# A change to a kernel

A Trainium2 kernel in Tile. Each change is traced through the code before it is run; then its result is given, and at the end why.

## The inputs

From the reference program:

~~~python
kernel_name = 'mk_cond_resid_d4_seqx_r4_9d0153'
~~~

The reference program's inputs, by name, type and shape:

~~~text
x: float32 [32, 64, 1024]
itok_B_78_3631: int32 [32]
itok_B_0_15: int32 [32]
itok_B_1_14: int32 [32]
itok_B_2_6: int32 [32]
L0_cond_log_dt: float32 [64]
L0_cond_C: float32 [64, 64, 2]
L0_cond_log_A_real: float32 [64, 64]
L0_cond_A_imag: float32 [64, 64]
L0_cond_D: float32 [64]
L1_cond_weight: float32 [16, 1024, 1024]
L2_cond_weight: float32 [16, 1024, 1024]
L3_cond_W_gate: float32 [2752, 1024]
L3_cond_W_up: float32 [2752, 1024]
L3_cond_W_down: float32 [1024, 2752]
L3_cond_A_gate: float32 [1, 16, 16, 1024]
L3_cond_B_gate: float32 [1, 16, 2752, 16]
L3_cond_A_up: float32 [1, 16, 16, 1024]
L3_cond_B_up: float32 [1, 16, 2752, 16]
L3_cond_A_down: float32 [1, 16, 16, 2752]
L3_cond_B_down: float32 [1, 16, 1024, 16]
~~~

## The kernel

This version passes the check below.

~~~python
import math
from contextlib import ExitStack
import concourse.bass as bass
import concourse.tile as tile
from concourse import mybir
from concourse._compat import with_exitstack
F32 = mybir.dt.float32
I32 = mybir.dt.int32
AF = mybir.ActivationFunctionType
ALU = mybir.AluOpType
SP = mybir.EngineType.SP
ACT = mybir.EngineType.Activation
P = 128
B, H, L = 32, 64, 1024
NS = 64
KT = L // P
NCK = 4
BC = B // NCK
TC = BC * H
F = 2752
FH = F // 2
FM = (FH + P - 1) // P
BLOCKS = ((0, 6), (6, FM))
MB = 6
SEG = 3
TH = TC // 2
KH = KT // 2
R = 16
NE = 16
NOTHER = BC * KT + BC // 2 + 1
AT_GATED, AT_DOWN = 4, 5
HG = 16
LQ = 32
KROW = P + L
TWO_PI = 2.0 * math.pi
MAGIC = 1.5 * 2.0**23
C1 = 6.28125
C2 = float(int((TWO_PI - C1) * 2.0**20) / 2.0**20)
C3 = TWO_PI - C1 - C2
LN2_HI = 0.693359375
LN2_LO = math.log(2.0) - LN2_HI
PI_IN = 3.1415925
CO_LVAL = 0
CO_PHI = CO_LVAL + 2 * LQ
CO_SGN = CO_PHI + 4
CO_POS = CO_SGN + 1
CO_R = CO_POS + KT
CO_OFF = CO_R + 1
CO_ID = CO_OFF + FM
CO_BM = CO_ID + P
CO_N = CO_BM + TC
@with_exitstack
def kernel_body(
    ctx: ExitStack,
    tc: tile.TileContext,
    consts: bass.AP,
    xt: bass.AP,
    xf: bass.AP,
    ssm: bass.AP,
    lens: bass.AP,
    ids: bass.AP,
    ids_lora: bass.AP,
    w1: bass.AP,
    w2: bass.AP,
    wg: bass.AP,
    wu: bass.AP,
    wd: bass.AP,
    ag: bass.AP,
    au: bass.AP,
    ad: bass.AP,
    bgu: bass.AP,
    bd: bass.AP,
    out: bass.AP,
):
    nc = tc.nc
    cpool = ctx.enter_context(tc.tile_pool(name="cpool", bufs=1))
    xpool = ctx.enter_context(tc.tile_pool(name="xpool", bufs=2))
    wpool = ctx.enter_context(tc.tile_pool(name="wpool", bufs=9))
    psum = ctx.enter_context(
        tc.tile_pool(name="psum", bufs=6, space=bass.MemoryType.PSUM)
    )
    dpool = ctx.enter_context(
        tc.tile_pool(name="dpool", bufs=1, space=bass.MemoryType.DRAM)
    )
    def ps_tile(name):
        return psum.tile([P, 512], F32, tag="ps", name=name)
    def acc_tile(name):
        return psum.tile([P, 512], F32, tag="acc", name=name, bufs=2)
    cst = cpool.tile([P, CO_N], F32, tag="cst", name="cst")
    nc.sync.dma_start(cst, consts)
    ident = cst[:, CO_ID : CO_ID + P]
    bmask = cst[:, CO_BM : CO_BM + TC]
    ids_sb = cpool.tile([1, 3 * B], I32, tag="ids", name="ids_sb")
    nc.sync.dma_start(ids_sb, ids)
    il = cpool.tile([P, NCK], I32, tag="il", name="il")
    nc.sync.dma_start(il, ids_lora)
    rowf = cpool.tile([P, NCK], F32, tag="rowf", name="rowf")
    nc.vector.tensor_scalar(
        rowf, il, float(R), cst[:, CO_R : CO_R + 1], ALU.mult, ALU.add
    )
    rows = cpool.tile([P, NCK, FM], I32, tag="rows", name="rows")
    for c in range(NCK):
        nc.vector.tensor_scalar(
            rows[:, c, :],
            cst[:, CO_OFF : CO_OFF + FM],
            rowf[:, c : c + 1],
            None,
            ALU.add,
        )
    def x_tile(pool, c, tag):
        return pool.tile([P, KT, TC], F32, tag=tag, name=f"x{c}")
    xs = [x_tile(xpool, c, "x") for c in range(2)]
    parked = []
    with tc.tile_pool(name="x2pool", bufs=1) as x2pool:
        late = [x_tile(x2pool, c, f"x{c}") for c in range(2, NCK)]
        convolution(tc, cst, xt, xf, ssm, lens, xs + late, ps_tile)
        for c, x_c in enumerate(late, 2):
            d = dpool.tile([P, KT, TC], F32, tag=f"xd{c}", name=f"xd{c}")
            nc.scalar.dma_start(d, x_c)
            parked.append(d)
    loads = []
    ypool = ctx.enter_context(tc.tile_pool(name="ypool", bufs=2))
    def adapter(w, layer, b0, done):
        c, lo = b0 // BC, (b0 % BC) * H
        es = []
        for b in (b0, b0 + 1):
            with ExitStack() as after:
                if len(loads) > 1:
                    after.enter_context(tc.issue_after(loads[-2]))
                es.append(
                    nc.values_load(
                        ids_sb[0:1, layer * B + b : layer * B + b + 1],
                        engines=[SP],
                        min_val=0,
                        max_val=NE - 1,
                    )
                )
        acc = [acc_tile(f"pa{layer}_{b0}_{i}") for i in range(2)]
        for kt in range(KT):
            if kt:
                yield
            wts = []
            for s, e in enumerate(es):
                wt = wpool.tile([P, L], F32, tag="w", name=f"wa{layer}_{b0 + s}_{kt}")
                load = nc.sync.dma_start(
                    wt, w[bass.ds(e, 1), kt].rearrange("e p f -> p (e f)")
                )
                wts.append(wt)
            for i in range(2):
                for s in range(2):
                    nc.tensor.matmul(
                        acc[i][s * H : (s + 1) * H, :],
                        xs[c][:, kt, lo + s * H : lo + (s + 1) * H],
                        wts[s][:, i * 512 : (i + 1) * 512],
                        start=(kt == 0),
                        stop=(kt == KT - 1),
                    )
        loads.append(load.ins)
        y = ypool.tile([P, L], F32, tag="y", name=f"y{layer}_{b0}")
        for i in range(2):
            nc.scalar.copy(y[:, i * 512 : (i + 1) * 512], acc[i])
        yield
        done.append((c, lo, y, f"{layer}_{b0}"))
    def residual(c, lo, y, name):
        for q in range(0, KT, 4):
            ps = ps_tile(f"py{name}_{q}").rearrange("p (k t) -> p k t", t=P)
            for i in range(4):
                nc.tensor.transpose(
                    ps[:, i, :], y[:, (q + i) * P : (q + i + 1) * P], ident
                )
            cols = xs[c][:, q : q + 4, lo : lo + P]
            nc.vector.tensor_add(cols, ps, cols)
    def adapters(c):
        first, second = [], []
        for i in range(BC // 2 + 1):
            if i < BC // 2:
                yield from adapter(w1, 0, c * BC + 2 * i, first)
            if i > 0:
                yield from adapter(w2, 1, c * BC + 2 * i - 2, second)
                if i < BC // 2:
                    residual(*first[i])
                residual(*second[i - 1])
                yield
            else:
                residual(*first[0])
                yield
    hpool = ctx.enter_context(tc.tile_pool(name="hpool", bufs=1))
    gpool = ctx.enter_context(tc.tile_pool(name="gpool", bufs=2))
    apool = ctx.enter_context(tc.tile_pool(name="apool", bufs=MB))
    def gather(table, c, piece, width, tag, name, bufs):
        t = gpool.tile([P, width], F32, tag=tag, name=name, bufs=bufs)
        nc.gpsimd.indirect_dma_start(
            out=t,
            out_offset=None,
            in_=table,
            in_offset=bass.IndirectOffsetOnAxis(
                ap=rows[:, c, piece : piece + 1], axis=0
            ),
        )
        return t
    cols = []
    def columns(table, c, n, name):
        raw = gpool.tile([P, BC, n, R], F32, tag="raw", name=f"raw_{name}", bufs=1)
        for b in range(BC):
            with ExitStack() as after:
                if len(cols) > 3:
                    after.enter_context(tc.issue_after(cols[-4]))
                e = nc.values_load(
                    ids_sb[0:1, 2 * B + c * BC + b : 2 * B + c * BC + b + 1],
                    engines=[ACT],
                    min_val=0,
                    max_val=NE - 1,
                )
            load = nc.scalar.dma_start(
                raw[:, b], table[bass.ds(e, 1)].rearrange("e p n r -> (e p) n r")
            )
            cols.append(load.ins)
        t = gpool.tile([P, n, BC, R], F32, tag="at", name=f"at_{name}", bufs=1)
        nc.scalar.copy(t, raw.rearrange("p b n r -> p n b r"))
        return t.rearrange("p n b r -> p n (b r)")
    FIRST, SECOND, BOTH = range(3)
    tms = {}
    for name in "gud":
        t = hpool.tile([P, 3, TH], F32, tag=f"tm_{name}", name=f"tm_{name}")
        nc.vector.memset(t, 0.0)
        tms[name] = t
    def low_rank(at, n, x_of, t, name, more=False):
        ps = ps_tile(f"pl_{name}")
        for i in range(n):
            x_i, k = x_of(i)
            for j in range(BC // 2):
                nc.tensor.matmul(
                    ps[2 * R * j : 2 * R * (j + 1), : 2 * H],
                    at[:k, i, 2 * R * j : 2 * R * (j + 1)],
                    x_i[:, 2 * H * j : 2 * H * (j + 1)],
                    start=(i == 0),
                    stop=(i == n - 1),
                )
        for j in range(BC // 2):
            r = slice(2 * R * j, 2 * R * (j + 1))
            half = j * 2 // (BC // 2)
            at_ = slice(2 * H * (j % 2), 2 * H * (j % 2 + 1))
            mask = bmask[r, 2 * H * j : 2 * H * (j + 1)]
            if more:
                v = gpool.tile([P, 2 * H], F32, tag="tv", name=f"tv_{name}_{j}")
                nc.vector.tensor_mul(v[r], ps[r, : 2 * H], mask)
                nc.vector.tensor_add(t[r, half, at_], t[r, half, at_], v[r])
            else:
                nc.vector.tensor_mul(t[r, half, at_], ps[r, : 2 * H], mask)
        q = slice(0, P // 2), slice(P // 2, P)
        nc.vector.tensor_copy(t[q[0], BOTH], t[q[0], FIRST])
        nc.vector.tensor_scalar(t[q[1], BOTH], t[q[1], SECOND], -1.0, None, ALU.mult)
    def stationary(w, n, name):
        s = gpool.tile([P, 3, KH, P], F32, tag="s", name=f"s_{name}")
        a11, a12, a21, a22 = (w[i][:, k, :n, :] for i in (0, 1) for k in (0, 1))
        s1, s2, s4 = (s[:, i, :n, :] for i in range(3))
        nc.vector.tensor_add(s1, a21, a22)
        nc.vector.tensor_sub(s2, s1, a11)
        nc.vector.tensor_sub(a21, a11, a21)
        nc.vector.tensor_sub(s4, a12, s2)
        return a11, a12, s4, a22, s1, s2, a21
    def moving(b11, b12, b21, b22, t1, t2, t3, t4):
        nc.vector.tensor_sub(t3, b22, b12)
        nc.vector.tensor_sub(t1, b12, b11)
        nc.vector.tensor_sub(t2, b22, t1)
        nc.vector.tensor_sub(t4, b21, t2)
        return b11, b21, b22, t4, t1, t2, t3
    def gated(c, m, xb, between):
        n = min(P, FH - m * P)
        bt = gather(bgu, c, m, 4 * P, "bgu", f"bgu_{c}_{m}", 2)
        bt = bt.rearrange("p (g i f) -> p g i f", g=2, i=2)
        cs = []
        for g, w in enumerate((wg, wu)):
            name = f"{c}_{m}_{g}"
            wt = []
            for i in (0, 1):
                t = wpool.tile([P, 2, KH, P], F32, tag="w", name=f"wf{i}_{name}")
                nc.sync.dma_start(t.rearrange("p k s f -> p (k s f)"), w[i, m])
                wt.append(t)
            ws = stationary(wt, KH, name)
            tm = tms["gu"[g]]
            def product(ps, j, start, lora=None):
                for kt in range(KH):
                    nc.tensor.matmul(
                        ps,
                        ws[j][:, kt, :n],
                        xb[j][:, kt, :],
                        start=start and kt == 0,
                        stop=lora is None and kt == KH - 1,
                        skip_group_check=True,
                    )
                if lora is not None:
                    i, tokens = lora
                    nc.tensor.matmul(
                        ps,
                        bt[:, g, i, :n],
                        tm[:, tokens],
                        start=False,
                        stop=True,
                        skip_group_check=True,
                    )
            pa, pb = (ps_tile(f"pf{i}_{name}") for i in range(2))
            (p1, p6), (p7, p5) = ((ps[:n, :TH], ps[:n, TH:]) for ps in (pa, pb))
            cq = gpool.tile([P, 4, TH], F32, tag=f"c{g}", name=f"c_{name}", bufs=1)
            u = gpool.tile([P, TH], F32, tag="u", name=f"u_{name}")
            product(p1, 0, True)
            nc.scalar.copy(u[:n], p1)
            product(p6, 5, False)
            nc.vector.tensor_add(u[:n], p6, u[:n])
            product(p7, 6, True, (1, SECOND))
            nc.vector.tensor_add(cq[:n, 3], p7, u[:n])
            product(p5, 4, False)
            nc.vector.tensor_add(cq[:n, 3], p5, cq[:n, 3])
            product(p1, 1, False, (0, FIRST))
            nc.scalar.copy(cq[:n, 0], p1)
            product(p5, 2, False, (0, SECOND))
            nc.vector.tensor_add(cq[:n, 1], p5, u[:n])
            product(p7, 3, False, (1, BOTH))
            nc.vector.tensor_add(cq[:n, 2], p7, u[:n])
            cs.append(cq)
            between(2 * m + g)
        act = apool.tile([P, 2, TC], F32, tag="act", name=f"act_{c}_{m}")
        a = act[:n].rearrange("p i (t n) -> p (i t) n", t=2)
        nc.scalar.activation(a, cs[0][:n], AF.Sigmoid)
        nc.vector.tensor_mul(a, a, cs[0][:n])
        nc.vector.tensor_mul(a, a, cs[1][:n])
        return act
    def ffn(c, others):
        pieces = [0, 0]
        def other(share, of=2 * FM * AT_GATED + 2 * KH * AT_DOWN):
            pieces[0] += share * NOTHER
            while pieces[1] * of < pieces[0]:
                next(others, None)
                pieces[1] += 1
        def between(i):
            if i == 0 and c and c + 1 < NCK:
                x_n = x_tile(xpool, c + 1, "x")
                nc.sync.dma_start(x_n, parked[c - 1])
                xs.append(x_n)
            other(AT_GATED if i else 0)
        x_c = xs[c]
        for name, table in (("g", ag), ("u", au)):
            at = columns(table, c, KT, f"{name}_{c}")
            low_rank(at, KT, lambda i: (x_c[:, i, :], P), tms[name], f"{name}_{c}")
        xq = [
            x_c[:, k * KH : (k + 1) * KH, t * TH : (t + 1) * TH]
            for k in (0, 1)
            for t in (0, 1)
        ]
        xd = hpool.tile([P, 7, KH, TH], F32, tag="xd", name=f"xd_{c}")
        for i, q in enumerate((0, 2, 3)):
            nc.scalar.copy(xd[:, 4 + i], xq[q])
        xb = moving(*xq, *(xd[:, i] for i in range(4)))
        xb = (xd[:, 4], xd[:, 5], xd[:, 6], *xb[3:])
        for block, (m0, m1) in enumerate(BLOCKS):
            nm = m1 - m0
            at = columns(ad[:, block, :, : 2 * nm], c, 2 * nm, f"d{block}_{c}")
            acts = []
            for m in range(m0, m1):
                acts.append(gated(c, m, xb, between))
            def k_of(m):
                return min(P, FH - m * P)
            def act_of(i):
                k = k_of(m0 + i % nm)
                return acts[i % nm][:k, i // nm], k
            td = tms["d"]
            low_rank(at, 2 * nm, act_of, td, f"d{block}_{c}", more=block > 0)
            last = m1 == FM
            if last:
                bt = gather(bd, c, 0, L, "bd", f"bd_{c}", 1)
            ab = []
            for i, act in enumerate(acts):
                k = k_of(m0 + i)
                t3 = apool.tile([P, 3, TH], F32, tag="actd", name=f"actd_{c}_{m0 + i}")
                q = [act[:k, h, t * TH : (t + 1) * TH] for h in (0, 1) for t in (0, 1)]
                ab.append(moving(*q, q[1], *(t3[:k, j] for j in range(3))))
            for h in range(KH):
                name = f"{c}_{block}_{h}"
                banks = [ps_tile(f"po{j}_{name}") for j in range(4)]
                home = {0: 0, 5: 1, 6: 2, 4: 3, 1: 4, 2: 5, 3: 6}
                pss = [banks[home[j] // 2][:, home[j] % 2 * TH :][:, :TH] for j in range(7)]
                for s0 in range(m0, m1, SEG):
                    nt = min(SEG, m1 - s0)
                    wt = []
                    for i in (0, 1):
                        t = wpool.tile([P, 2, KH, P], F32, tag="w", name=f"wd{i}_{name}_{s0}")
                        nc.sync.dma_start(t[:, :, :nt], wd[i, h, :, :, s0 : s0 + nt])
                        wt.append(t)
                    ws = stationary(wt, nt, f"{name}_{s0}")
                    for j in (0, 5, 6, 4, 1, 2, 3):
                        lora = {1: (0, FIRST), 2: (0, SECOND), 3: (1, BOTH), 6: (1, SECOND)}
                        lora = lora.get(j) if last and s0 + nt == m1 else None
                        for i in range(nt):
                            m = s0 + i
                            k = k_of(m)
                            nc.tensor.matmul(
                                pss[j],
                                ws[j][:k, i, :],
                                ab[m - m0][j],
                                start=(m == m0 and home[j] % 2 == 0),
                                stop=(m == m1 - 1 and lora is None),
                                skip_group_check=True,
                            )
                        if lora is not None:
                            i, tokens = lora
                            o = (h + i * KH) * P
                            nc.tensor.matmul(
                                pss[j],
                                bt[:, o : o + P],
                                td[:, tokens],
                                start=False,
                                stop=True,
                                skip_group_check=True,
                            )
                u = gpool.tile([P, 3, TH], F32, tag="uo", name=f"uo_{name}", bufs=1)
                p1, p2, p3, p4, p5, p6, p7 = pss
                x11, x12, x21, x22 = (
                    x_c[:, h + i * KH, t * TH : (t + 1) * TH] for i in (0, 1) for t in (0, 1)
                )
                u1, u2, u3 = (u[:, i] for i in range(3))
                nc.scalar.copy(u1, p1)
                nc.vector.tensor_add(u2, p6, u1)
                nc.vector.tensor_add(u3, p7, u2)
                nc.vector.tensor_add(x22, p5, x22)
                nc.vector.tensor_add(x12, p5, x12)
                nc.vector.tensor_add(x22, x22, u3)
                nc.vector.tensor_add(x12, x12, u2)
                nc.vector.tensor_add(x11, p2, x11)
                nc.vector.tensor_add(x11, x11, u1)
                nc.vector.tensor_add(x12, p3, x12)
                nc.vector.tensor_add(x21, p4, x21)
                nc.vector.tensor_add(x21, x21, u3)
                if last:
                    for i in (0, 1):
                        ht = h + i * KH
                        nc.scalar.dma_start(out[c, ht], x_c[:, ht, :])
                other(AT_DOWN)
    for _ in adapters(0):
        pass
    for c in range(NCK):
        others = adapters(c + 1) if c + 1 < NCK else iter(())
        ffn(c, others)
        for _ in others:
            pass
def convolution(tc, cst, xt, xf, ssm, lens, xs, ps_tile):
    nc = tc.nc
    with ExitStack() as ctx:
        s1 = ctx.enter_context(tc.tile_pool(name="s1", bufs=1))
        s2 = ctx.enter_context(tc.tile_pool(name="s2", bufs=2))
        s3 = ctx.enter_context(tc.tile_pool(name="s3", bufs=3))
        dram = ctx.enter_context(
            tc.tile_pool(name="kdram", bufs=1, space=bass.MemoryType.DRAM)
        )
        par = s1.tile([P, 6, H], F32, tag="par", name="par")
        nc.sync.dma_start(par, ssm)
        ln = s1.tile([P, B], I32, tag="len", name="ln")
        nc.sync.dma_start(ln, lens.partition_broadcast(P))
        aim, cre, cim, dskip = (par[:, i, :] for i in range(2, 6))
        n_small = [0]
        def small():
            n_small[0] += 1
            return s1.tile([P, H], F32, tag=f"sm{n_small[0]}", name=f"sm{n_small[0]}")
        def col(i):
            return cst[:, i : i + 1]
        def tt(o, a, b, op):
            nc.vector.tensor_tensor(o, a, b, op)
            return o
        def sine(theta, phi, turns, new):
            k, r = new("k"), new("r")
            nc.vector.tensor_scalar(k, theta, 1.0 / TWO_PI, turns, ALU.mult, ALU.add)
            nc.vector.tensor_scalar(k, k, MAGIC, MAGIC, ALU.add, ALU.subtract)
            nc.vector.scalar_tensor_tensor(r, k, -C1, theta, ALU.mult, ALU.add)
            nc.vector.scalar_tensor_tensor(r, k, -C2, r, ALU.mult, ALU.add)
            nc.vector.scalar_tensor_tensor(r, k, -C3, r, ALU.mult, ALU.add)
            nc.vector.tensor_scalar(r, r, phi, PI_IN, ALU.add, ALU.min)
            nc.vector.tensor_scalar(r, r, -PI_IN, None, ALU.max)
            s = new("s")
            nc.scalar.activation(s, r, AF.Sin)
            return s
        def exponential(v):
            n = v.shape[1]
            def new(name, dtype=F32):
                return s1.tile([P, n], dtype, tag=f"ex{name}", name=f"ex{name}")
            k, r, q, e = new("k"), new("r"), new("q"), new("e", I32)
            nc.vector.tensor_scalar(k, v, 1.0 / math.log(2.0), MAGIC, ALU.mult, ALU.add)
            nc.vector.tensor_scalar(k, k, MAGIC, -126.0, ALU.subtract, ALU.max)
            nc.vector.tensor_scalar(k, k, 127.0, None, ALU.min)
            nc.vector.scalar_tensor_tensor(r, k, -LN2_HI, v, ALU.mult, ALU.add)
            nc.vector.scalar_tensor_tensor(r, k, -LN2_LO, r, ALU.mult, ALU.add)
            nc.vector.tensor_scalar(q, r, 1.0 / math.factorial(8), None, ALU.mult)
            for i in range(7, 0, -1):
                nc.vector.scalar_tensor_tensor(
                    q, q, 1.0 / math.factorial(i), r, ALU.add, ALU.mult
                )
            nc.vector.tensor_scalar(e, k, 127.0, None, ALU.add)
            nc.vector.tensor_scalar(e, e, 23, None, ALU.logical_shift_left)
            nc.vector.scalar_tensor_tensor(
                k, q, 1.0, e.bitcast(F32), ALU.add, ALU.mult
            )
            return k
        x, y = small(), small()
        ex = exponential(par[:, 0:2, :].rearrange("p i h -> p (i h)"))
        dt, ea = ex[:, :H], ex[:, H:]
        nc.vector.scalar_tensor_tensor(x, ea, -1.0, dt, ALU.mult, ALU.mult)
        tt(y, aim, dt, ALU.mult)
        t, em, ep = small(), small(), small()
        nc.scalar.activation(t, x, AF.Tanh, scale=0.5)
        nc.vector.tensor_scalar(em, t, -1.0, 1.0, ALU.mult, ALU.add)
        nc.vector.reciprocal(em, em)
        nc.vector.scalar_tensor_tensor(em, t, 2.0, em, ALU.mult, ALU.mult)
        nc.vector.tensor_scalar(ep, em, 1.0, None, ALU.add)
        yh = small()
        nc.vector.tensor_scalar(yh, y, 0.5, None, ALU.mult)
        sh = sine(yh, 0.0, 0.0, lambda _: small())
        ch = sine(yh, math.pi / 2, 0.25, lambda _: small())
        zr, zi, u = small(), small(), small()
        nc.vector.scalar_tensor_tensor(u, ep, 2.0, sh, ALU.mult, ALU.mult)
        tt(zi, u, ch, ALU.mult)
        tt(u, u, sh, ALU.mult)
        tt(zr, em, u, ALU.subtract)
        nr, ni, v = small(), small(), small()
        tt(nr, zr, cre, ALU.mult)
        tt(v, zi, cim, ALU.mult)
        tt(nr, nr, v, ALU.subtract)
        tt(ni, zr, cim, ALU.mult)
        tt(v, zi, cre, ALU.mult)
        tt(ni, ni, v, ALU.add)
        den, w, ctr, cti = small(), small(), small(), small()
        tt(den, ea, ea, ALU.mult)
        tt(w, aim, aim, ALU.mult)
        tt(den, den, w, ALU.add)
        nc.vector.reciprocal(den, den)
        nc.vector.tensor_scalar(den, den, col(CO_SGN), None, ALU.mult)
        tt(ctr, ni, aim, ALU.mult)
        tt(w, nr, ea, ALU.mult)
        tt(ctr, ctr, w, ALU.subtract)
        tt(ctr, ctr, den, ALU.mult)
        tt(cti, ni, ea, ALU.mult)
        tt(w, nr, aim, ALU.mult)
        nc.vector.scalar_tensor_tensor(cti, cti, -1.0, w, ALU.mult, ALU.subtract)
        tt(cti, cti, den, ALU.mult)
        lnf = s1.tile([P, B], F32, tag="lnf", name="lnf")
        nc.vector.tensor_copy(lnf, ln)
        mask = s1.tile([P, KT, B], F32, tag="mask", name="mask")
        for kt in range(KT):
            nc.vector.tensor_scalar(
                mask[:, kt, :], lnf, col(CO_POS + kt), None, ALU.is_gt
            )
        maskf = mask.rearrange("p k b -> p (k b)")
        for c in range(NCK):
            nc.scalar.dma_start(xs[c], xt[:, c])
        zero = s1.tile([HG, P], F32, tag="zero", name="zero")
        nc.vector.memset(zero, 0.0)
        def kernels(g):
            h0 = g * HG
            shape = [P, HG, LQ]
            def over_l(ap):
                return ap[:, h0 : h0 + HG].unsqueeze(2).to_broadcast(shape)
            def over_h(at):
                return cst[:, at : at + LQ].unsqueeze(1).to_broadcast(shape)
            n = [0]
            def big(tag):
                n[0] += 1
                return s1.tile(shape, F32, tag=f"b{tag}", name=f"b{tag}{g}_{n[0]}")
            def powers(at, tag):
                theta, rho = big(f"th{tag}"), big(f"rho{tag}")
                tt(theta, over_l(y), over_h(at), ALU.mult)
                tt(rho, over_l(x), over_h(at), ALU.mult)
                nc.scalar.activation(rho, rho, AF.Exp)
                return theta, rho
            th1, rho1 = powers(CO_LVAL, "1")
            th2, rho2 = powers(CO_LVAL + LQ, "2")
            def flat_sine(theta, i, tag):
                return sine(
                    theta.rearrange("p h l -> p (h l)"),
                    col(CO_PHI + i),
                    col(CO_PHI + 2 + i),
                    lambda q: big(q if q == "k" else f"{q}{tag}").rearrange("p h l -> p (h l)"),
                ).rearrange("p (h l) -> p h l", l=LQ)
            p1 = flat_sine(th1, 0, "p")
            q1 = flat_sine(th1, 1, "q")
            p2 = flat_sine(th2, 0, "e")
            gt = s2.tile(shape, F32, tag="gt", name=f"gt{g}")
            et = s2.tile(shape, F32, tag="et", name=f"et{g}")
            tt(et, p2, rho2, ALU.mult)
            tt(p1, p1, over_l(ctr), ALU.mult)
            tt(q1, q1, over_l(cti), ALU.mult)
            tt(p1, p1, q1, ALU.add)
            tt(gt, p1, rho1, ALU.mult)
            ps = ps_tile(f"pk{g}")
            for i in range(HG):
                nc.tensor.matmul(
                    ps[:LQ, i * LQ : (i + 1) * LQ],
                    gt[:, i, :],
                    et[:, i, :],
                    start=True,
                    stop=True,
                )
            ks = s2.tile([LQ, HG, LQ], F32, tag="ks", name=f"ks{g}")
            nc.vector.tensor_copy(ks.rearrange("a h b -> a (h b)"), ps[:LQ, : HG * LQ])
            k0 = ks[0:1, :, 0]
            tt(k0, k0, dskip[0:1, h0 : h0 + HG], ALU.add)
            kp = dram.tile([HG, KROW], F32, tag=f"kp{g}", name=f"kp{g}")
            nc.scalar.dma_start(kp[:, :P], zero)
            nc.scalar.dma_start(kp[:, P:].rearrange("h (a b) -> a h b", b=LQ), ks)
            return kp
        def convolve(g, kp):
            for h0 in range(0, HG, 4):
                ha = g * HG + h0
                uf = s3.tile([P, 4, KT, B], F32, tag="uf", name=f"uf{ha}")
                nc.sync.dma_start(uf, xf[:, ha : ha + 4])
                tmp = s2.tile([P, 4, KT * B], F32, tag="tmp", name=f"tmp{ha}")
                for i in range(0, 4, 2):
                    hk = s3.tile([P, 2, L], F32, tag="hk", name=f"hk{ha + i}")
                    nc.sync.dma_start(
                        hk,
                        bass.AP(
                            tensor=kp.tensor,
                            offset=kp[h0 + i : h0 + i + 1, 1:2].offset,
                            ap=[[1, P], [KROW, 2], [1, L]],
                        ),
                    )
                    ps = ps_tile(f"pc{ha + i}").rearrange("p (i t) -> p i t", i=2)
                    for j in range(2):
                        for d in range(KT):
                            nc.tensor.matmul(
                                ps[:, j, d * B :],
                                hk[:, j, d * P : (d + 1) * P],
                                uf[:, i + j, : KT - d, :].rearrange("p k b -> p (k b)"),
                                start=(d == 0),
                                stop=(d == KT - 1),
                            )
                    tt(
                        tmp[:, i : i + 2, :],
                        ps,
                        maskf.unsqueeze(1).to_broadcast([P, 2, KT * B]),
                        ALU.mult,
                    )
                tv = tmp.rearrange("p i (k b) -> p k b i", b=B)
                for c in range(NCK):
                    xv = xs[c].rearrange("p k (b h) -> p k b h", h=H)[
                        :, :, :, ha : ha + 4
                    ]
                    tt(xv, xv, tv[:, :, c * BC : (c + 1) * BC, :], ALU.add)
        ready = kernels(0)
        for g in range(H // HG):
            nxt = kernels(g + 1) if g + 1 < H // HG else None
            convolve(g, ready)
            ready = nxt
def _constants(np):
    p = np.arange(P)
    im = p >= NS
    c = np.zeros((P, CO_N), np.float32)
    c[:, CO_LVAL : CO_LVAL + LQ] = LQ * np.arange(LQ)
    c[:, CO_LVAL + LQ : CO_LVAL + 2 * LQ] = np.arange(LQ)
    for i, turns in enumerate((np.where(im, 0.0, 0.25), np.where(im, 0.25, 0.5))):
        c[:, CO_PHI + i] = TWO_PI * turns
        c[:, CO_PHI + 2 + i] = turns
    c[:, CO_SGN] = np.where(im, -2.0, 2.0)
    c[:, CO_POS : CO_POS + KT] = p[:, None] + P * np.arange(KT)
    c[:, CO_R] = p % R
    c[:, CO_OFF : CO_OFF + FM] = NE * R * np.arange(FM)
    c[:, CO_ID : CO_ID + P] = np.eye(P)
    c[:, CO_BM : CO_BM + TC] = 0.5 * (p[:, None] // R == np.arange(TC) // H)
    return c
def _layouts(np, v):
    cont = np.ascontiguousarray
    def pad(a, axis, size):
        width = [(0, 0)] * a.ndim
        width[axis] = (0, size - a.shape[axis])
        return np.pad(a, width)
    x = v["x"]
    xt = x.reshape(NCK, TC, KT, P).transpose(3, 0, 2, 1)
    xf = x.reshape(B, H, KT, P)[..., ::-1].transpose(3, 1, 2, 0)
    def states(a):
        return np.concatenate([a.T, a.T])
    c = v["L0_cond_C"]
    ssm = np.stack(
        [
            np.broadcast_to(v["L0_cond_log_dt"], (P, H)),
            states(v["L0_cond_log_A_real"]),
            states(v["L0_cond_A_imag"]),
            states(c[..., 0]),
            states(c[..., 1]),
            np.broadcast_to(v["L0_cond_D"], (P, H)),
        ],
        axis=1,
    )
    def adapters(w):
        return w.transpose(0, 2, 1).reshape(NE, KT, P, L)
    def halves(w, axis):
        w = np.moveaxis(w, axis, 0).reshape(2, FH, -1)
        return pad(w, 1, FM * P).reshape(2, FM, P, -1)
    def hidden(w):
        w = halves(w, 0).reshape(2, FM, P, KT, P)
        return w.transpose(0, 1, 4, 3, 2).reshape(2, FM, P, L)
    wd = halves(v["L3_cond_W_down"], 1).reshape(2, FM, P, 2, KH, P)
    wd = wd.transpose(3, 4, 2, 0, 1, 5)
    def a_columns(a):
        return a[0].reshape(NE, R, KT, P).transpose(0, 3, 2, 1)
    ag, au = a_columns(v["L3_cond_A_gate"]), a_columns(v["L3_cond_A_up"])
    a = halves(v["L3_cond_A_down"][0].reshape(NE * R, F), 1)
    a = a.reshape(2, FM, P, NE, R).transpose(3, 2, 0, 1, 4)
    ad = np.zeros((NE, len(BLOCKS), P, 2 * MB, R), np.float32)
    for i, (m0, m1) in enumerate(BLOCKS):
        ad[:, i, :, : 2 * (m1 - m0)] = a[:, :, :, m0:m1].reshape(NE, P, -1, R)
    def b_rows(b):
        b = halves(b[0].transpose(1, 0, 2).reshape(F, NE * R), 0)
        return b.transpose(1, 3, 0, 2).reshape(FM, NE * R, 2 * P)
    bgu = np.stack([b_rows(v["L3_cond_B_gate"]), b_rows(v["L3_cond_B_up"])], axis=2)
    bd = v["L3_cond_B_down"][0].transpose(0, 2, 1).reshape(NE * R, L)
    ids = np.stack([v["itok_B_0_15"], v["itok_B_1_14"], v["itok_B_2_6"]])
    ids = ids.reshape(1, 3 * B)
    lora = np.repeat(v["itok_B_2_6"].reshape(NCK, BC), R, axis=1).T
    arrays = {
        "consts": _constants(np),
        "xt": xt,
        "xf": xf,
        "ssm": ssm,
        "lens": v["itok_B_78_3631"],
        "ids": ids,
        "ids_lora": lora,
        "w1": adapters(v["L1_cond_weight"]),
        "w2": adapters(v["L2_cond_weight"]),
        "wg": hidden(v["L3_cond_W_gate"]),
        "wu": hidden(v["L3_cond_W_up"]),
        "wd": wd,
        "ag": ag,
        "au": au,
        "ad": ad,
        "bgu": bgu.reshape(FM * NE * R, 4 * P),
        "bd": bd,
    }
    return {k: cont(a) for k, a in arrays.items()}
def kernel(**inputs):
    import numpy as np
    import concourse.bacc as bacc
    from concourse.bass_utils import run_bass_kernel_spmd
    arrays = _layouts(np, {k: np.asarray(a) for k, a in inputs.items()})
    nc = bacc.Bacc("TRN2", target_bir_lowering=False, num_devices=1)
    args = [
        nc.dram_tensor(
            f"in_{k}", a.shape, mybir.dt.from_np(a.dtype), kind="ExternalInput"
        ).ap()
        for k, a in arrays.items()
    ]
    out = nc.dram_tensor("out_y", (NCK, KT, P, TC), F32, kind="ExternalOutput").ap()
    with tile.TileContext(nc) as tc:
        kernel_body(tc, *args, out)
    r = run_bass_kernel_spmd(
        nc, [{f"in_{k}": a for k, a in arrays.items()}], core_ids=[0]
    )
    y = r.results[0]["out_y"]
    y = y.reshape(NCK, KT, P, BC, H).transpose(0, 3, 4, 1, 2)
    return np.ascontiguousarray(y.reshape(B, H, L))
~~~

## The check

Each version is built for the chip and then run in the instruction-level simulator with its race detector on. The run must end, and the outputs must be finite and agree with the reference within bounds. A version can fail by a data race, a semaphore race, a deadlock, NaN or inf, wrong values, a read of memory that it has not written, or a refusal by the build. The simulator fills memory that was never written with NaN and refuses most reads of bytes that still belong to an earlier tile. Tile gives a tile its slot at its first write; tiles of one tag take their slots in the order in which the code first writes them, while other ready work may be reordered; a deadlock over slots is found when the kernel is built. The race detector takes semaphore waits and drains, with what follows from them, as order. Queue order serves between TensorE's matmuls and transposes, except in the row-tile case below; on another engine it does not order a compute instruction's write after an earlier compute instruction's read, whatever the distance. It also counts as data races, when nothing orders them, two engines on one PSUM bank and 32-partition quadrant, reads included; two matmuls from different row tiles of one tiling mode into one bank and quadrant; and two Pool instructions in which different Q7 cores both read or both write the same 16 partitions, the cores being counted from each operand's start partition. A wait on an engine's compute instruction covers its earlier compute instructions. Most reads of SBUF or PSUM bytes last written under another tensor's name are refused, padding included.

## Change 1, to the kernel above

~~~diff
--- before.py
+++ after.py
@@ -8,6 +8,7 @@
 I32 = mybir.dt.int32
 AF = mybir.ActivationFunctionType
 ALU = mybir.AluOpType
+PE = mybir.EngineType.PE
 SP = mybir.EngineType.SP
 ACT = mybir.EngineType.Activation
 P = 128
@@ -27,7 +28,7 @@
 KH = KT // 2
 R = 16
 NE = 16
-NOTHER = BC * KT + BC // 2 + 1
+NPIECE = 2 * BC
 AT_GATED, AT_DOWN = 4, 5
 HG = 16
 LQ = 32
@@ -120,7 +121,7 @@
             parked.append(d)
     loads = []
     ypool = ctx.enter_context(tc.tile_pool(name="ypool", bufs=2))
-    def adapter(w, layer, b0, done):
+    def adapter(w, layer, b0, pending):
         c, lo = b0 // BC, (b0 % BC) * H
         es = []
         for b in (b0, b0 + 1):
@@ -137,8 +138,10 @@
                 )
         acc = [acc_tile(f"pa{layer}_{b0}_{i}") for i in range(2)]
         for kt in range(KT):
-            if kt:
+            if kt == KH:
                 yield
+            if kt == (c == 0) and pending:
+                residual(*pending.pop())
             wts = []
             for s, e in enumerate(es):
                 wt = wpool.tile([P, L], F32, tag="w", name=f"wa{layer}_{b0 + s}_{kt}")
@@ -159,8 +162,8 @@
         y = ypool.tile([P, L], F32, tag="y", name=f"y{layer}_{b0}")
         for i in range(2):
             nc.scalar.copy(y[:, i * 512 : (i + 1) * 512], acc[i])
+        pending.append((c, lo, y, f"{layer}_{b0}"))
         yield
-        done.append((c, lo, y, f"{layer}_{b0}"))
     def residual(c, lo, y, name):
         for q in range(0, KT, 4):
             ps = ps_tile(f"py{name}_{q}").rearrange("p (k t) -> p k t", t=P)
@@ -171,19 +174,14 @@
             cols = xs[c][:, q : q + 4, lo : lo + P]
             nc.vector.tensor_add(cols, ps, cols)
     def adapters(c):
-        first, second = [], []
-        for i in range(BC // 2 + 1):
-            if i < BC // 2:
-                yield from adapter(w1, 0, c * BC + 2 * i, first)
+        pending = []
+        n = BC // 2
+        for i in range(n + 1):
+            if i < n:
+                yield from adapter(w1, 0, c * BC + 2 * i, pending)
             if i > 0:
-                yield from adapter(w2, 1, c * BC + 2 * i - 2, second)
-                if i < BC // 2:
-                    residual(*first[i])
-                residual(*second[i - 1])
-                yield
-            else:
-                residual(*first[0])
-                yield
+                yield from adapter(w2, 1, c * BC + 2 * i - 2, pending)
+        residual(*pending.pop())
     hpool = ctx.enter_context(tc.tile_pool(name="hpool", bufs=1))
     gpool = ctx.enter_context(tc.tile_pool(name="gpool", bufs=2))
     apool = ctx.enter_context(tc.tile_pool(name="apool", bufs=MB))
@@ -218,10 +216,10 @@
         t = gpool.tile([P, n, BC, R], F32, tag="at", name=f"at_{name}", bufs=1)
         nc.scalar.copy(t, raw.rearrange("p b n r -> p n b r"))
         return t.rearrange("p n b r -> p n (b r)")
-    FIRST, SECOND, BOTH = range(3)
+    FIRST, SECOND = slice(0, P // 2), slice(P // 2, P)
     tms = {}
     for name in "gud":
-        t = hpool.tile([P, 3, TH], F32, tag=f"tm_{name}", name=f"tm_{name}")
+        t = hpool.tile([P, TH], F32, tag=f"tm_{name}", name=f"tm_{name}")
         nc.vector.memset(t, 0.0)
         tms[name] = t
     def low_rank(at, n, x_of, t, name, more=False):
@@ -238,18 +236,25 @@
                 )
         for j in range(BC // 2):
             r = slice(2 * R * j, 2 * R * (j + 1))
-            half = j * 2 // (BC // 2)
             at_ = slice(2 * H * (j % 2), 2 * H * (j % 2 + 1))
             mask = bmask[r, 2 * H * j : 2 * H * (j + 1)]
             if more:
                 v = gpool.tile([P, 2 * H], F32, tag="tv", name=f"tv_{name}_{j}")
                 nc.vector.tensor_mul(v[r], ps[r, : 2 * H], mask)
-                nc.vector.tensor_add(t[r, half, at_], t[r, half, at_], v[r])
+                nc.vector.tensor_add(t[r, at_], t[r, at_], v[r])
             else:
-                nc.vector.tensor_mul(t[r, half, at_], ps[r, : 2 * H], mask)
-        q = slice(0, P // 2), slice(P // 2, P)
-        nc.vector.tensor_copy(t[q[0], BOTH], t[q[0], FIRST])
-        nc.vector.tensor_scalar(t[q[1], BOTH], t[q[1], SECOND], -1.0, None, ALU.mult)
+                nc.vector.tensor_mul(t[r, at_], ps[r, : 2 * H], mask)
+    def expand(pairs, t):
+        for pair in pairs:
+            for rows_, (ps, b, start) in zip((FIRST, SECOND), pair):
+                nc.tensor.matmul(
+                    ps,
+                    b[rows_],
+                    t[rows_],
+                    start=start,
+                    stop=True,
+                    skip_group_check=True,
+                )
     def stationary(w, n, name):
         s = gpool.tile([P, 3, KH, P], F32, tag="s", name=f"s_{name}")
         a11, a12, a21, a22 = (w[i][:, k, :n, :] for i in (0, 1) for k in (0, 1))
@@ -269,6 +274,8 @@
         n = min(P, FH - m * P)
         bt = gather(bgu, c, m, 4 * P, "bgu", f"bgu_{c}_{m}", 2)
         bt = bt.rearrange("p (g i f) -> p g i f", g=2, i=2)
+        b0 = bt[SECOND, :, 0, :n]
+        nc.vector.tensor_sub(b0, b0, bt[SECOND, :, 1, :n])
         cs = []
         for g, w in enumerate((wg, wu)):
             name = f"{c}_{m}_{g}"
@@ -279,44 +286,37 @@
                 wt.append(t)
             ws = stationary(wt, KH, name)
             tm = tms["gu"[g]]
-            def product(ps, j, start, lora=None):
+            def product(ps, j, start):
                 for kt in range(KH):
                     nc.tensor.matmul(
                         ps,
                         ws[j][:, kt, :n],
                         xb[j][:, kt, :],
                         start=start and kt == 0,
-                        stop=lora is None and kt == KH - 1,
+                        stop=kt == KH - 1,
                         skip_group_check=True,
                     )
-                if lora is not None:
-                    i, tokens = lora
-                    nc.tensor.matmul(
-                        ps,
-                        bt[:, g, i, :n],
-                        tm[:, tokens],
-                        start=False,
-                        stop=True,
-                        skip_group_check=True,
-                    )
-            pa, pb = (ps_tile(f"pf{i}_{name}") for i in range(2))
-            (p1, p6), (p7, p5) = ((ps[:n, :TH], ps[:n, TH:]) for ps in (pa, pb))
+            pa, pb, pc = (ps_tile(f"pf{i}_{name}")[:n, :TH] for i in range(3))
             cq = gpool.tile([P, 4, TH], F32, tag=f"c{g}", name=f"c_{name}", bufs=1)
             u = gpool.tile([P, TH], F32, tag="u", name=f"u_{name}")
-            product(p1, 0, True)
-            nc.scalar.copy(u[:n], p1)
-            product(p6, 5, False)
-            nc.vector.tensor_add(u[:n], p6, u[:n])
-            product(p7, 6, True, (1, SECOND))
-            nc.vector.tensor_add(cq[:n, 3], p7, u[:n])
-            product(p5, 4, False)
-            nc.vector.tensor_add(cq[:n, 3], p5, cq[:n, 3])
-            product(p1, 1, False, (0, FIRST))
-            nc.scalar.copy(cq[:n, 0], p1)
-            product(p5, 2, False, (0, SECOND))
-            nc.vector.tensor_add(cq[:n, 1], p5, u[:n])
-            product(p7, 3, False, (1, BOTH))
-            nc.vector.tensor_add(cq[:n, 2], p7, u[:n])
+            bg = bt[:, g, :, :n]
+            product(pa, 0, True)
+            nc.scalar.copy(u[:n], pa)
+            product(pb, 5, True)
+            nc.scalar.copy(cq[:n, 3], pb)
+            nc.vector.tensor_add(u[:n], cq[:n, 3], u[:n])
+            product(pc, 6, True)
+            nc.vector.tensor_add(cq[:n, 3], pc, u[:n])
+            expand((((pa, bg[:, 0], False), (pb, bg[:, 1], True)),), tm)
+            product(pa, 1, False)
+            nc.scalar.copy(cq[:n, 0], pa)
+            product(pb, 4, False)
+            nc.vector.tensor_add(cq[:n, 3], pb, cq[:n, 3])
+            product(pc, 3, False)
+            expand((((pc, bg[:, 1], False), (pb, bg[:, 0], False)),), tm)
+            nc.vector.tensor_add(cq[:n, 2], pc, u[:n])
+            product(pb, 2, False)
+            nc.vector.tensor_add(cq[:n, 1], pb, u[:n])
             cs.append(cq)
             between(2 * m + g)
         act = apool.tile([P, 2, TC], F32, tag="act", name=f"act_{c}_{m}")
@@ -325,19 +325,7 @@
         nc.vector.tensor_mul(a, a, cs[0][:n])
         nc.vector.tensor_mul(a, a, cs[1][:n])
         return act
-    def ffn(c, others):
-        pieces = [0, 0]
-        def other(share, of=2 * FM * AT_GATED + 2 * KH * AT_DOWN):
-            pieces[0] += share * NOTHER
-            while pieces[1] * of < pieces[0]:
-                next(others, None)
-                pieces[1] += 1
-        def between(i):
-            if i == 0 and c and c + 1 < NCK:
-                x_n = x_tile(xpool, c + 1, "x")
-                nc.sync.dma_start(x_n, parked[c - 1])
-                xs.append(x_n)
-            other(AT_GATED if i else 0)
+    def prepare(c):
         x_c = xs[c]
         for name, table in (("g", ag), ("u", au)):
             at = columns(table, c, KT, f"{name}_{c}")
@@ -351,7 +339,22 @@
         for i, q in enumerate((0, 2, 3)):
             nc.scalar.copy(xd[:, 4 + i], xq[q])
         xb = moving(*xq, *(xd[:, i] for i in range(4)))
-        xb = (xd[:, 4], xd[:, 5], xd[:, 6], *xb[3:])
+        return (xd[:, 4], xd[:, 5], xd[:, 6], *xb[3:])
+    def ffn(c, xb, others):
+        x_c = xs[c]
+        ready = None
+        due = [0, 0]
+        def other(share, of=2 * FM * AT_GATED + (2 * KH - 2) * AT_DOWN):
+            due[0] += share * (NPIECE + 1)
+            while due[1] * of < due[0]:
+                next(others, None)
+                due[1] += 1
+        def between(i):
+            if i == 0 and c and c + 1 < NCK:
+                x_n = x_tile(xpool, c + 1, "x")
+                nc.sync.dma_start(x_n, parked[c - 1])
+                xs.append(x_n)
+            other(AT_GATED)
         for block, (m0, m1) in enumerate(BLOCKS):
             nm = m1 - m0
             at = columns(ad[:, block, :, : 2 * nm], c, 2 * nm, f"d{block}_{c}")
@@ -364,20 +367,25 @@
                 k = k_of(m0 + i % nm)
                 return acts[i % nm][:k, i // nm], k
             td = tms["d"]
-            low_rank(at, 2 * nm, act_of, td, f"d{block}_{c}", more=block > 0)
             last = m1 == FM
             if last:
                 bt = gather(bd, c, 0, L, "bd", f"bd_{c}", 1)
+                bt = bt.rearrange("p (i h f) -> p i h f", i=2, f=P)
+                nc.vector.tensor_sub(bt[SECOND, 0], bt[SECOND, 0], bt[SECOND, 1])
             ab = []
             for i, act in enumerate(acts):
                 k = k_of(m0 + i)
-                t3 = apool.tile([P, 3, TH], F32, tag="actd", name=f"actd_{c}_{m0 + i}")
+                t3 = apool.tile([P, 4, TH], F32, tag="actd", name=f"actd_{c}_{m0 + i}")
                 q = [act[:k, h, t * TH : (t + 1) * TH] for h in (0, 1) for t in (0, 1)]
-                ab.append(moving(*q, q[1], *(t3[:k, j] for j in range(3))))
+                ab.append(moving(*q, *(t3[:k, j] for j in range(4))))
             for h in range(KH):
                 name = f"{c}_{block}_{h}"
+                if last and h == KH - 1 and c + 1 < NCK:
+                    for _ in others:
+                        pass
+                    ready = prepare(c + 1)
                 banks = [ps_tile(f"po{j}_{name}") for j in range(4)]
-                home = {0: 0, 5: 1, 6: 2, 4: 3, 1: 4, 2: 5, 3: 6}
+                home = {0: 0, 5: 1, 6: 2, 4: 3, 1: 4, 3: 5, 2: 6}
                 pss = [banks[home[j] // 2][:, home[j] % 2 * TH :][:, :TH] for j in range(7)]
                 for s0 in range(m0, m1, SEG):
                     nt = min(SEG, m1 - s0)
@@ -387,9 +395,7 @@
                         nc.sync.dma_start(t[:, :, :nt], wd[i, h, :, :, s0 : s0 + nt])
                         wt.append(t)
                     ws = stationary(wt, nt, f"{name}_{s0}")
-                    for j in (0, 5, 6, 4, 1, 2, 3):
-                        lora = {1: (0, FIRST), 2: (0, SECOND), 3: (1, BOTH), 6: (1, SECOND)}
-                        lora = lora.get(j) if last and s0 + nt == m1 else None
+                    for j in (0, 5, 6, 4, 1, 3, 2):
                         for i in range(nt):
                             m = s0 + i
                             k = k_of(m)
@@ -398,20 +404,20 @@
                                 ws[j][:k, i, :],
                                 ab[m - m0][j],
                                 start=(m == m0 and home[j] % 2 == 0),
-                                stop=(m == m1 - 1 and lora is None),
+                                stop=(m == m1 - 1),
                                 skip_group_check=True,
                             )
-                        if lora is not None:
-                            i, tokens = lora
-                            o = (h + i * KH) * P
-                            nc.tensor.matmul(
-                                pss[j],
-                                bt[:, o : o + P],
-                                td[:, tokens],
-                                start=False,
-                                stop=True,
-                                skip_group_check=True,
+                        if j == 4 and last and s0 + nt == m1:
+                            b = bt[:, :, h]
+                            expand(
+                                (
+                                    ((pss[1], b[:, 0], False), (pss[4], b[:, 1], False)),
+                                    ((pss[3], b[:, 1], False), (pss[2], b[:, 0], False)),
+                                ),
+                                td,
                             )
+                    if h == 0 and s0 == m0:
+                        low_rank(at, 2 * nm, act_of, td, f"d{block}_{c}", more=block > 0)
                 u = gpool.tile([P, 3, TH], F32, tag="uo", name=f"uo_{name}", bufs=1)
                 p1, p2, p3, p4, p5, p6, p7 = pss
                 x11, x12, x21, x22 = (
@@ -434,14 +440,15 @@
                     for i in (0, 1):
                         ht = h + i * KH
                         nc.scalar.dma_start(out[c, ht], x_c[:, ht, :])
-                other(AT_DOWN)
-    for _ in adapters(0):
-        pass
-    for c in range(NCK):
-        others = adapters(c + 1) if c + 1 < NCK else iter(())
-        ffn(c, others)
-        for _ in others:
+                if not last or h < KH - 2:
+                    other(AT_DOWN)
+        return ready
+    with tc.manual_schedule(engines={PE}):
+        for _ in adapters(0):
             pass
+        xb = prepare(0)
+        for c in range(NCK):
+            xb = ffn(c, xb, adapters(c + 1) if c + 1 < NCK else iter(()))
 def convolution(tc, cst, xt, xf, ssm, lens, xs, ps_tile):
     nc = tc.nc
     with ExitStack() as ctx:
~~~

### Trace

**Step 1. The hunks.**
- `PE` is added. `NOTHER` becomes `NPIECE = 16`.
- `adapter` takes `pending`, yields at kt 4 and at the end, and runs `residual` at kt 0 or 1. Tags: acc, ps, w, y.
- `adapters` keeps a single list and drains it with one last pop.
- `tm_*` shrinks from [P,3,TH] to [P,TH]. `FIRST` and `SECOND` become partition slices. `expand` issues matmuls with 64 contraction rows.
- `gated` modifies `bt` in place and uses three ps tiles instead of two.
- `prepare` is split out of `ffn` and called at the last h of the last block.
- `actd` grows to four planes. `low_rank` for down moves after segment 0 of h 0. `home` and the j order change.
- The main part runs under `tc.manual_schedule(engines={PE})`.

**Step 2. Is each residual applied before the next layer reads it?** In `adapters(0)`:
- w1 pair 0 leaves item w1/0.
- w1 pair 1 pops it at kt 1 (`kt == (c == 0)`, True equals 1) and leaves w1/1.
- w2 pair 0 reads columns already updated by w1/0. It pops w1/1 and leaves w2/0.

In the middle, w1 pair 2 pops w2/0 and w2 pair 1 pops w1/2, after w1/1 was applied. At i=4 only w2 pair 3 runs. w1/3 was popped by w2 pair 2, so its input is complete. It pops w2/2 and appends w2/3, which the final pop takes. For c=0, the kt 0 matmuls that precede the pop touch a different pair's columns. For c>0 the pop is at kt 0, and the list never holds more than one item, so two y slots suffice.

**Step 3. Piece counts.** Eight adapters times two yields give 16. Shares are 22*4 = 88, plus 4*5 for block 0, plus 2*5 for block 1 (h 0 and 1), which is 118 = 22*4 + 6*5. `due` reaches 17, which also runs the last residual. `for _ in others` before `prepare(c + 1)` catches any remainder.

**Step 4. Does a chunk exist when it is read?** With c=1, `between(0)` appends x2 before `other`, and the generator body reads `xs[2]` only after that. x2 takes x0's slot, and x0's last output DMAs belong to the previous `ffn`. With c=0, xs[1] is already present. `prepare(c+1)` rewrites `xd`, whose readers are the gated products of c, all written earlier. It also rewrites tm_g and tm_u, which are likewise finished with.

**Step 5. Gated algebra and bits.** With U2 = p1+p6 and U3 = U2+p7, the targets are C11 = p1+p2+B0T1, C12 = U2+p5+p3+B0T2, C21 = U3+p4+B1T1, C22 = U3+p5+B1T2.
- pa: product 0 with start, copied to u. Then B0 on rows 0:64 with start False, then product 1. This gives C11.
- pb: product 5 with start, copied out, u = U2. Then B1 on rows 64:128 with start True overwrites the old sum, and product 4 adds p5. cq3 = U3+p5+B1T2 is C22.
- pc: p7 with start, cq3 = U3. Then p4 and B1T1 are added, and plus u this gives C21.
- pb next gets b[:,0] on SECOND, which is B0−B1, so it holds p5+B0T2. Product 2 adds p3, and plus u this gives C12.

The start=True expand writes n partitions (128, or 96 at m=10), and product 4 covers the same quadrants and columns. The set bits are those later accumulated upon.

**Step 6. Are the masked tokens right with the BOTH plane gone?** j=0 writes rows 0:32, columns 0:128; j=1 rows 32:64, columns 128:256; j=2 and 3 the same columns on rows 64:128. The other cells stay zero from the memset. Rows 0:64 carry T1 and rows 64:128 carry T2. The 64-row contraction separates them exactly.

**Step 7. Row tiles into one bank?** The Trainium skill's PSUM page says two TensorE writes from different row tiles of one mode into one bank and quadrant collide. In gated, pa and pc get only FIRST and pb only SECOND, twice. For down, `home` gives bank 2 to products 1 and 3, bank 1 to 6 and 4, bank 3 to 2. The expand writes pss[1] FIRST (bank 2), pss[4] SECOND (bank 1), pss[3] FIRST (bank 2), pss[2] SECOND (bank 3). No bank sees both row tiles. Had the old home stood, products 1 and 2 would have shared bank 2 across row tiles. The products on either side use the whole array, another tiling mode, so queue order stands. Slot reuse goes through evacuation waits.

**Step 8. Down starts and algebra.** Block 1 covers m 6..10 in segments 6..8 and 9..10. Starts occur at m=6 for homes 0, 2, 4 and 6. In order 0,5,6,4,1,3,2, each odd home (5, 4, 3) follows the even one of its bank. The expand comes in the segment at 9, after all seven have been started. p2 gets B0T1, p5 gets B1T2 (C12 and C22), p3 gets (B0−B1)T2, p4 gets B1T1. The four outputs are right. `(i h f)` matches the old offset (h+i*KH)*P.

**Step 9. Delayed low_rank.** It now runs after `moving`. The old call overwrote q[1] in act; the new one writes only t3's four planes, so act remains intact. It reads `at`, a single slot whose next writer is the following `columns` call, issued later. td is filled at h 0 after segment 6, before the expand at segment 9. Four po banks plus one pl make five of six ps slots.

**Step 10. Space.** tm loses 3 × 2 KiB = 6144 B; actd gains 6 × 1024 = 6144 B. The net is zero. PSUM stays at 6 + 2 banks.

**Step 11. Operands.** `bt[SECOND, ...]` sub: output and both inputs start at partition 64, in one quadrant, in SBUF. The gather writes all of bt first. Matmul operands both start at 64 with K=64, a legal row tile. Each new DVE add has at most one PSUM input.

**Step 12. PE in written order: does a cycle arise?** Gated needs three ps slots, evacuated by ACT and DVE work that depends only on earlier PE work. The residual transposes wait on copies of the previous adapter's acc. `prepare` precedes the first write of the four po banks at h 3, so its pl tiles meet free slots. Nine w slots cover pairs of loads in order. The act slots of block 1 wait on block 0's products, which are earlier. No backward wait is seen. How `manual_schedule` works inside is not printed.

**Step 13. Weighing.** No fault was found. The riskiest new access is the pair of 64-row matmuls into shared banks, closed by `home = {0: 0, 5: 1, 6: 2, 4: 3, 1: 4, 3: 5, 2: 6}`, which keeps each bank to one row tile. The next riskiest is the late read of act, closed by `moving(*q, *(t3[:k, j] for j in range(4)))`. The remaining doubt is the builder's handling of the fixed PE order. The forecast is a pass.

Verdict before the run: it passes the check (chance of passing: 84 in 100).

### Result

The version passed the check. It also gave the right result on a Trainium2 chip.

## Why change 1 passed

A near version failed with a data race:

~~~text
PsumBankConflict: PSUM bank conflict (core 0): PE WRITE(po2_0_1_0_5043) and the earlier PE WRITE(po2_0_1_0_5043) both use PSUM bank 1, partitions 0-31, and nothing orders them: the earlier instruction is PE instruction #2262 and engine PE is only synchronized with PE instructions through #2253. PSUM collision: two Tensor Engine matmuls from different row tiles (stationary operands at SBUF partitions 0 and 64, tiling mode 64x128) write the same PSUM bank quadrant (partitions 0-127 and 0-127) without ordering. The PE array runs different row tiles of one tiling mode concurrently; on trn2 this is NRT error 1004 (PSUM_COLLISION) at 4 or more fp32 columns per matmul and silently wrong sums at 1-2 [cut]
~~~

From that version to this one:

~~~diff
--- before.py
+++ after.py
@@ -386,5 +386,5 @@
                     ready = prepare(c + 1)
                 banks = [ps_tile(f"po{j}_{name}") for j in range(4)]
-                home = {0: 0, 5: 1, 6: 2, 4: 3, 1: 4, 2: 5, 3: 6}
+                home = {0: 0, 5: 1, 6: 2, 4: 3, 1: 4, 3: 5, 2: 6}
                 pss = [banks[home[j] // 2][:, home[j] % 2 * TH :][:, :TH] for j in range(7)]
                 for s0 in range(m0, m1, SEG):
@@ -396,5 +396,5 @@
                         wt.append(t)
                     ws = stationary(wt, nt, f"{name}_{s0}")
-                    for j in (0, 5, 6, 4, 1, 2, 3):
+                    for j in (0, 5, 6, 4, 1, 3, 2):
                         for i in range(nt):
                             m = s0 + i
~~~

The change adds matmuls that contract only 64 rows. In `expand`, `FIRST` operands start at partition 0 and `SECOND` operands at 64, so they are different row tiles. The PSUM skill page and the near version's message state the rule: two row tiles of one tiling mode must not write one bank and quadrant unordered.

In the down projection, `expand` writes `pss[1]` FIRST, `pss[4]` SECOND, `pss[3]` FIRST and `pss[2]` SECOND. With `home = {0: 0, 5: 1, 6: 2, 4: 3, 1: 4, 3: 5, 2: 6}`, `pss[1]` and `pss[3]` share `po2`, both FIRST. `pss[4]` lies in `po1` and `pss[2]` in `po3`, so no bank meets both row tiles.

The near version had `2: 5, 3: 6`, which put `pss[2]` into `po2` beside `pss[1]`. Its message names `po2_0_1_0` for both writes, with stationary operands at partitions 0 and 64 in mode 64x128. It does not say which products collide; likely they are `pss[1]` and `pss[2]`, the only pair of opposite halves in that tile.

The loop order `(0, 5, 6, 4, 1, 3, 2)` follows the homes. Only even homes start, so product 1 must open its bank before product 3 adds there; the near version's order `(0, 5, 6, 4, 1, 2, 3)` also has 1 before 3, so it is the map that removes the collision. In `gated`, `pa` and `pc` take only FIRST and `pb` only SECOND.

The trace in hindsight. The forecast was right. Step 7 decided it: it assigned each of the four `expand` writes to a bank, and predicted that under the old map products 1 and 2 would share bank 2 across row tiles, which the near version's message bears out for `po2`. Step 8 rightly closed the start flags.

The recount agrees: 16 yields, a share total of 118, 17 calls of `next`, and 6144 B lost and gained.

Step 12 rested on the unprinted inside of `manual_schedule`. The pass settles that doubt for the build and simulator, and the right result on the chip settles it for that run.

To carry over. When a full-height matmul is replaced by two matmuls on partition halves 0 and 64, list the PSUM bank of every output and check that no bank receives both halves unordered. When accumulators are moved between banks for that, check again that the product carrying `start` is issued first in its bank.
